# A change to a kernel

A Trainium2 kernel in raw Bass. Each change is traced through the code before it is run; then its result is given, and at the end why.

## The kernel

This version passes the check below. Parts that the changes do not touch are left out, as marked.

~~~python
from contextlib import ExitStack
import concourse.bass as bass
from concourse import mybir
ALU = mybir.AluOpType
ACT = mybir.ActivationFunctionType
AX = mybir.AxisListType
F32 = mybir.dt.float32
F16 = mybir.dt.float16
I32 = mybir.dt.int32
P = 128
HI, LO = 0, 1
PASSES = ((HI, HI), (LO, HI), (HI, LO))
SX = 8.0
SWB = 8.0
SH0 = SX * SWB
SW = 64.0
SWC = 32.0
SH1 = SX * SWC
SA = 512.0
LORA_SCALE = 2.0
EPS_TOPK = 1e-6
FAR = 1e30
def build_program(nc, cond_row, cond_er, xT, x, wc, mask, bias0, router, w0, wbase, bias1, lora_a, lora_b,
                  gate, w1, out):
    _, KT, N = xT.shape
    D = KT * P
    B = cond_er.shape[1]
    G = wc.shape[1]
    E = gate.shape[2]
    S = N // B
    NT = N // P
    TPB = S // P
    PAIRS = E // 2
    PW = 2 * D
    NEXP, WE = w1.shape[1:]
    FT = 3
    F = (WE - FT * D) // (2 * KT)
    FS = [min(P, F - P * f) for f in range(FT)]
    SHARED = NEXP - E
    FLAT = NEXP * WE
    NP = NT
    PIECE = FLAT // NP
    K_TOP = 2
# ... lines 44 to 50 stand in the diff
    with ExitStack() as ctx:
        def sb(name, shape, dt, where=ctx):
            return where.enter_context(nc.sbuf_tensor(name, shape, dt))
        def sem(name):
            return ctx.enter_context(nc.semaphore(name))
        def flat(ap):
            return ap.rearrange("p a b -> p (a b)")
        xs = sb("xs", [P, NT, 2, KT, P], F16)
        hs = sb("hs", [P, 2, KT, N], F16)
        x1 = sb("x1", [P, NT, D], F32)
        w1s = sb("w1s", [P, 2, FLAT], F16)
        wls = sb("wls", [P, B, 2, KT, D], F16)
# ... lines 63 to 65 left out
        ercol = sb("ercol", [P, B], F32)
        b_in = sb("b_in", [P, 2, KT], F32)
        b_sc = sb("b_sc", [P, 2, KT], F32)
        ident = sb("ident", [P, P], F32)
        ident16 = sb("ident16", [P, P], F16)
        before = sb("before", [P, P], F16)
        ones16 = sb("ones16", [P, P], F16)
        zrow = sb("zrow", [P, 2 * D], F16)
        rank_e = sb("rank_e", [P, E], F32)
# ... lines 75 to 80 stand in the diff
        coef = sb("coef", [P, NT, E], F32)
        sel16 = sb("sel16", [P, 2 * NT, E], F16)
        st = sb("st", [P, 9, NT], F32)
        M1, K1, M2, SUM, S2, REC, BIAS, W1, W2 = (st[:, i, :] for i in range(9))
# ... lines 85 to 87 left out
        idx = sb("idx", [P, 2, NT], I32)
# ... lines 89 to 91 left out
        exp_warm = sb("exp_warm", [1, 1], F32)
        l0 = ExitStack()
        w0s = sb("w0s", [P, 2, KT, E * D], F16, l0)
# ... lines 95 to 100 left out
        second = ExitStack()
        piece = sb("piece", [P, 2, PIECE], F32, second)
        la = sb("la", [P, D], F32, second)
        lb = sb("lb", [P, D], F32, second)
        lbw = sb("lbw", [P, 2, D], F32, second)
        wb_in = sb("wb_in", [P, KT * D], F32, second)
        wl = sb("wl", [P, 2, KT * D], F32, second)
# ... lines 108 to 111 left out
        acts = sb("acts", [P, 2, FT, 2, S], F16)
        rows = sb("rows", [P, 2, 2 * D], F16)
        rT = sb("rT", [P, 2, 2, KT, P], F16)
# ... lines 115 to 128 stand in the diff
                 "s_ra s_rx s_rg s_ru s_rsil s_rprod s_rhi s_rlo s_rc s_rcx s_rd s_ry s_cmb").split()
        sm = {n: sem(n) for n in names}
        s_wc = [sem(f"s_wc{c}") for c in range(4)]
        s_xin = [sem(f"s_xin{c}") for c in range(B)]
        s_w0in = [sem(f"s_w0in{c}") for c in range(PAIRS)]
# ... lines 134 to 140 stand in the diff
            o = e * WE + k * 2 * F + g * F + f * P
            return w1s[:, hl, o:o + FS[f]]
        def w_dn(hl, e, f):
            o = e * WE + KT * 2 * F + f * D
# ... lines 145 to 150 stand in the diff
            return not isinstance(i, int) or i >= 2
        def landed(i, par):
# ... lines 153 to 163 left out
        def _(sp):
# ... lines 165 to 195 left out
            def step(s, par):
                if known(s + 4):
                    sp.wait_ge(sm["s_ra"], s + 3)
                    load(s + 4, par)
                if known(s - 1):
                    sp.wait_ge(sm["s_ry"], s)
                    sp.dma_start(slot_out[bass.ds((s - 1) * P, P), :], yb[:, 1 - par]).then_inc(s_yst[1 - par], 16)
            sp.wait_ge(sm["s_scat"], 16 * K_TOP * NT)
# ... lines 204 to 214 stand in the diff
            def link(ins):
                done[0] += 1
                ins.then_inc(sm["s_pool"], 1)
                pool.wait_ge(sm["s_pool"], done[0])
# ... lines 219 to 242 left out
            for i in range(NP):
                pool.wait_ge(sm["s_pcsc"], i + 1)
                nc.gpsimd.tensor_tensor(w1s[:, LO, i * PIECE:(i + 1) * PIECE], piece[:, i % 2],
                                        w1s[:, HI, i * PIECE:(i + 1) * PIECE], ALU.subtract).then_inc(sm["s_pclo"], 1)
            pool.wait_ge(sm["s_zero"], 16)
            pool.wait_ge(sm["s_idx"], 1)
            pool.wait_ge(sm["s_rows"], NT)
            for t in range(NT):
                for k in range(K_TOP):
                    pool.indirect_dma_start(slot_rows, bass.IndirectOffsetOnAxis(idx[:, k, t:t + 1], 0),
                                            xs[:, t].rearrange("p a k n -> p (a k n)"), None).then_inc(sm["s_scat"], 16)
# ... lines 254 to 264 stand in the diff
                for o in range(KT):
                    i = layer * B * KT + c * KT + o
                    act.wait_ge(sm["s_h"], i + 1)
                    nc.scalar.activation(hs[:, HI, o, c * S:(c + 1) * S], bank[4 + i % 2][:], ACT.Identity,
                                         bias=b_sc[:, layer, o:o + 1]).then_inc(sm["s_hhi"], 1)
            def x_hi(c):
                act.wait_ge(s_xin[c], 16)
                nc.scalar.activation(chunk(c, HI), x_in[:, c % 2].rearrange("p k (t n) -> p k t n", n=P), ACT.Copy,
                                     scale=SX).then_inc(sm["s_xhi"], 1)
# ... lines 274 to 306 left out
            w0_hi(0)
            h_hi(0, 2)
# ... lines 309 to 359 stand in the diff
                act.wait_ge(sm["s_gu"], i + 1)
                if i >= 2:
# ... lines 362 to 373 stand in the diff
                    act.wait_ge(sm["s_rg"], i + 1)
                    if again(i):
                        act.wait_ge(sm["s_rprod"], i - 1)
                    nc.scalar.activation(sil[:, q, 0:F], bank[2 * q][:, 0:F], ACT.Silu,
                                         scale=1.0 / (SH1 * SW)).then_inc(sm["s_rsil"], 1)
# ... lines 379 to 381 left out
                    nc.scalar.activation(ract[:, q, HI], prod[:, q, 0:F], ACT.Copy).then_inc(sm["s_rhi"], 1)
                i = s - 1
                if known(i):
                    act.wait_ge(sm["s_rd"], i + 1)
# ... lines 386 to 395 stand in the diff
            done = [0]
            def link(ins):
                done[0] += 1
                ins.then_inc(sm["s_dve"], 1)
                dve.wait_ge(sm["s_dve"], done[0])
            def h_lo(layer, c):
                for o in range(KT):
                    i = layer * B * KT + c * KT + o
                    dve.wait_ge(sm["s_hhi"], i + 1)
                    nc.vector.scalar_tensor_tensor(hs[:, LO, o, c * S:(c + 1) * S], bank[4 + i % 2][:],
                                                   b_sc[:, layer, o:o + 1], hs[:, HI, o, c * S:(c + 1) * S],
                                                   ALU.add, ALU.subtract).then_inc(sm["s_hlo"], 1)
# ... lines 408 to 419 left out
            nc.vector.tensor_scalar(b_sc[:, 1], b_in[:, 1], SH1, None, ALU.mult).then_inc(sm["s_bsc"], 1)
# ... lines 421 to 438 left out
            nc.vector.scalar_tensor_tensor(rs[:, :, LO].rearrange("p a k e -> p a (k e)"),
                                           rin[:].rearrange("p a k e -> p a (k e)"), SW,
                                           rs[:, :, HI].rearrange("p a k e -> p a (k e)"),
                                           ALU.mult, ALU.subtract).then_inc(sm["s_rsp"], 1)
            masked(2)
            wb_lo(1)
            masked(3)
            h_lo(0, 0)
# ... lines 447 to 534 stand in the diff
                link(nc.vector.tensor_scalar(cnt[:], bank[6][:, NT * E:NT * E + E], float(P - 1), None, ALU.add))
                link(nc.vector.tensor_scalar(cnt[:], cnt[:], 7, None, ALU.arith_shift_right))
                link(nc.vector.tensor_copy(scan[:, 0, PAD:], cnt[:]))
                for i, d in enumerate((1, 2, 4)):
                    a, b = scan[:, i % 2], scan[:, (i + 1) % 2]
                    link(nc.vector.tensor_tensor(b[:, PAD:], a[:, PAD:], a[:, PAD - d:PAD - d + E], ALU.add))
                upto = scan[:, 1, PAD:]
                link(nc.vector.tensor_tensor(base[:], upto, cnt[:], ALU.subtract))
                link(nc.vector.scalar_tensor_tensor(t2[:], per_expert(base[:]), float(P), rank, ALU.mult, ALU.add))
                link(nc.vector.tensor_tensor(t1[:], oh1[:], t2[:], ALU.mult))
                link(nc.vector.tensor_reduce(W1, t1[:], AX.X, ALU.add))
# ... lines 546 to 551 stand in the diff
                link(nc.vector.tensor_scalar(tef[:], tef[:], float(E - 1), float(WE), ALU.min, ALU.mult))
                link(nc.vector.tensor_scalar(te[:], tef[:], float(SHARED * WE), None, ALU.add))
                for n, first_tile in enumerate((2, 3, 5, 6)):
# ... lines 555 to 563 stand in the diff
                dve.wait_ge(sm["s_sil"], i + 1)
                if i >= 2:
                    dve.wait_ge(sm["s_alo"], i - 1)
                    dve.wait_ge(sm["s_ahi"], i - 1)
                nc.vector.scalar_tensor_tensor(prod[0:M, i % 2], bank[2 * (i % 2) + 1][0:M],
                                               SA / (SH1 * SW), sil[0:M, i % 2], ALU.mult,
                                               ALU.mult).then_inc(sm["s_prod"], 1)
# ... lines 571 to 598 stand in the diff
                    dve.wait_ge(sm["s_rc"], i + 1)
                    if again(i):
# ... lines 601 to 607 left out
                if known(i):
# ... lines 609 to 611 left out
                    nc.vector.tensor_copy(rT[:, par].rearrange("p a k n -> p (a k n)").bitcast(F32),
                                          bank[4][:, 0:D]).then_inc(sm["s_rx"], 1)
                i = s + 1
                if known(i):
                    dve.wait_ge(sm["s_ru"], i + 1)
                    dve.wait_ge(sm["s_rsil"], i + 1)
                    nc.vector.scalar_tensor_tensor(prod[:, q, 0:F], bank[2 * q + 1][:, 0:F], SA / (SH1 * SW),
                                                   sil[:, q, 0:F], ALU.mult, ALU.mult).then_inc(sm["s_rprod"], 1)
# ... lines 620 to 636 stand in the diff
                for i, (l, r) in enumerate(terms):
                    mm = nc.tensor.matmul(out_ap, l, r, start=(i == 0), stop=(i == len(terms) - 1))
                if s is not None:
                    mm.then_inc(sm[s], 1)
                return mm
            for g in range(G):
                if g % 2 == 0:
                    pe.wait_ge(s_wc[g // 2], 16)
                for b in range(2):
                    pe.wait_ge(sm["s_diag"], 2 * g + b + 1)
                    mm = nc.tensor.matmul(bank[6 + b][:], diag[:, b, g], wc_in[:, g], start=(g == 0), stop=(g == G - 1))
# ... lines 648 to 657 left out
            def logits(layer, c):
                pe.wait_ge(sm["s_hlo"], (layer * B + c + 1) * KT)
                for t in range(c * TPB, (c + 1) * TPB):
# ... lines 661 to 667 stand in the diff
                pe.wait_ge(sm["s_wblo"], c + 1)
                project(0, c)
                if c >= 1:
# ... lines 671 to 684 stand in the diff
                    if t >= c * TPB + 2:
                        pe.wait_ge(sm["s_rows"], t - 1)
                    for a in range(2):
                        for k in range(KT):
                            o = (a * KT + k) * P
                            mm = nc.tensor.transpose(bank16[4 + t % 2][:, o:o + P], hs[:, a, k, t * P:(t + 1) * P],
# ... lines 691 to 746 stand in the diff
                mm.then_inc(sm["s_gu"], 1)
            def ranks():
                pe.wait_ge(sm["s_sel"], 1)
                sel = sel16[:].rearrange("p t e -> p (t e)")
                nc.tensor.matmul(bank[6][:, 0:NT * E], before[:], sel[:, NT * E:], start=True, stop=False)
                for d in range(1, NT):
                    nc.tensor.matmul(bank[6][:, 0:NT * E], ones16[:], sel[:, (NT - d) * E:(2 * NT - d) * E],
                                     start=False, stop=(d == NT - 1))
                for t in range(NT, 2 * NT):
                    mm = nc.tensor.matmul(bank[6][:, NT * E:NT * E + E], ones16[:], sel[:, t * E:(t + 1) * E],
# ... lines 757 to 770 stand in the diff
                    skip_runtime_bounds_check_because="the table's entries are clamped where it is made")[1]
            def step(s, par, down_at, gate_at):
                q = 1 - par
                i = s + 2
                if known(i):
# ... lines 776 to 778 left out
                    for a in range(2):
                        for k in range(KT):
                            o = (a * KT + k) * P
                            mm = nc.tensor.transpose(bank16[4][:, o:o + P], rows[:, par, o:o + P], ident16[:])
# ... lines 783 to 792 left out
                if known(i):
                    pe.wait_ge(sm["s_rlo"], i + 1)
                    for f in range(FT):
                        for a in range(2):
                            o = (2 * f + a) * P
                            mm = nc.tensor.transpose(bank16[5][0:FS[f], o:o + P],
                                                     ract[:, par, a, f * P:f * P + FS[f]], ident16[:])
                    mm.then_inc(sm["s_rc"], 1)
                i = s + 2
                if known(i):
                    pe.wait_ge(sm["s_rx"], i + 1)
                    for g, done in enumerate(("s_rg", "s_ru")):
# ... lines 805 to 811 stand in the diff
                gate_at = experts(te[0:1, s + 2:s + 3])[0] if known(s + 2) else None
# ... lines 813 to 819 left out
            for s in range(3 + 2 * LOOPS, TILES + 1):
# ... lines 821 to 829 stand in the diff
           L1_cond_W_base, L1_cond_b_base, L1_cond_As, L1_cond_Bs, L1_ffn_gate_w, L1_ffn_exp_gate,
# ... lines 831 to 834 left out
    Bb, S, D = x.shape
    N, KT = Bb * S, D // P
    E, R, _ = L1_cond_As.shape
    F = L1_ffn_exp_gate.shape[2]
# ... lines 839 to 851 left out
    ins = {
        "cond_row": c(cond_8).reshape(1, -1),
        "cond_er": np.ascontiguousarray(np.repeat(c(cond_8).T, R, axis=0)),
        "xT": by_k(tok.T),
        "x": np.ascontiguousarray(tok.reshape(N // P, P, D).transpose(1, 0, 2)),
        "wc": np.ascontiguousarray(c(L0_cond_weight).reshape(E, D, KT, P).transpose(3, 0, 2, 1).reshape(P, E, KT * D)),
# ... lines 858 to 877 left out
~~~

## The check

Each version is built for the chip and then run in the instruction-level simulator with its race detector on. The run must end, and the outputs must be finite and agree with the reference within bounds. A version can fail by a data race, a semaphore race, a deadlock, NaN or inf, wrong values, a read of memory that it has not written, or a refusal by the build. The simulator fills memory that was never written with NaN and refuses most reads of bytes that still belong to an earlier tile.

## Change 1, to the kernel above

~~~diff
--- before.py
+++ after.py
@@ -44,7 +44,10 @@
     TILES = (N * K_TOP + E * (P - 1)) // P
     PAD = E // 2
     LOOPS = (TILES - 5) // 2
+    TWO = NT // 2
     UN = SHARED * B
+    EARLY = B + 1
+    YR = 8
     w1_flat = w1.rearrange("p e w -> p (e w)")
     slot_rows = nc.dram_tensor("slot_rows", (TILES * P, 2 * D), F16).ap()
     slot_out = nc.dram_tensor("slot_out", (TILES * P, D), F32).ap()
@@ -75,6 +78,7 @@
         tile_no = sb("tile_no", [1, TILES, E], F32)
         t1 = sb("t1", [P, NT, E], F32)
         t2 = sb("t2", [P, NT, E], F32)
+        lg = sb("lg", [P, NT, E], F32)
         ex = sb("ex", [P, NT, E], F32)
         oh1 = sb("oh1", [P, NT, E], F32)
         oh2 = sb("oh2", [P, NT, E], F32)
@@ -115,14 +119,14 @@
         ract = sb("ract", [P, 2, 2, F], F16)
         aT = sb("aT", [P, 2, FT, 2, P], F16)
         yb = sb("yb", [P, 2, D], F32)
-        yg = sb("yg", [P, 4, K_TOP, D], F32)
+        yg = sb("yg", [P, YR, K_TOP, D], F32)
         wc_in = x1[:].rearrange("p a b -> p (a b)").rearrange("p (g w) -> p g w", g=G)
         w0_in = [w1s[:, hl, FLAT - 2 * KT * PW:].bitcast(F32).rearrange("p (k w) -> p k w", k=KT) for hl in range(2)]
         diag_at = FLAT - 2 * KT * PW - 2 * 2 * G * P
         diag = w1s[:, HI, diag_at:diag_at + 2 * 2 * G * P].bitcast(F32).rearrange("p (b g m) -> p b g m", b=2, g=G)
         bank = [ctx.enter_context(nc.psum_tensor(f"bank{i}", [P, 512], F32)) for i in range(8)]
         bank16 = [b[:].bitcast(F16) for b in bank]
-        names = ("s_small s_mask s_xm s_bsc s_lbw s_lora s_wacc s_wbhi s_wblo s_xhi s_xsc s_xlo s_diag s_wbp "
+        names = ("s_lg s_small s_mask s_xm s_bsc s_lbw s_lora s_wacc s_wbhi s_wblo s_xhi s_xsc s_xlo s_diag s_wbp "
                  "s_h s_hhi s_hlo s_w0hi s_w0sc s_w0lo s_wlf s_wlhi s_wllo s_log s_dve s_pool s_exp s_exq s_r0 s_ffn "
                  "s_comb s_bias s_tr s_trhi s_trlo s_pchi s_pcsc s_pclo s_gu s_sil s_prod s_ahi s_alo s_dn s_acc "
                  "s_const s_rsp s_out s_lw s_zero s_rt s_rows s_sel s_rank s_idx s_scat s_w12 "
@@ -134,7 +138,7 @@
         s_piece = [sem(f"s_piece{c}") for c in range(NP)]
         s_row = [sem(f"s_row{c}") for c in range(2)]
         s_yst = [sem(f"s_yst{c}") for c in range(2)]
-        s_yg = [sem(f"s_yg{c}") for c in range(4)]
+        s_yg = [sem(f"s_yg{c}") for c in range(YR)]
         SMALL = 16 * 6
         block = ctx.enter_context(nc.Block())
         def w_gu(hl, e, k, g, f):
@@ -145,6 +149,10 @@
             return w1s[0:FS[f], hl, o:o + D]
         def chunk(c, hl):
             return xs[:, c * TPB:(c + 1) * TPB, hl].rearrange("p t k n -> p k t n")
+        def down_bank(u, q):
+            return bank[4 + (q if u >= 2 else q % 2)]
+        def turned():
+            return bank[6][:, 0:2 * D].rearrange("p (t k n) -> p t k n", t=2, k=KT)
         def known(i):
             return not isinstance(i, int) or 0 <= i < TILES
         def again(i):
@@ -204,11 +212,11 @@
             load(0, 0)
             load(1, 1)
             run_tiles(sp, step, 4)
-            for b in range(B):
-                sp.wait_ge(sm["s_acc"], (UN - B + b + 1) * TPB)
-                sp.wait_ge(sm["s_cmb"], (b + 1) * TPB * K_TOP)
-                sp.dma_start(out[:, b * TPB:(b + 1) * TPB], x1[:, b * TPB:(b + 1) * TPB]).then_inc(sm["s_out"], 16)
-            sp.wait_ge(sm["s_out"], 16 * B)
+            for t in range(0, NT, 2):
+                sp.wait_ge(sm["s_acc"], (UN - B) * TPB + t + 2)
+                sp.wait_ge(sm["s_cmb"], (t + 2) * K_TOP)
+                sp.dma_start(out[:, t:t + 2], x1[:, t:t + 2]).then_inc(sm["s_out"], 16)
+            sp.wait_ge(sm["s_out"], 16 * TWO)
         @block.gpsimd
         def _(pool):
             done = [0]
@@ -254,11 +262,11 @@
             pool.wait_ge(s_yst[0], 16 * ((TILES + 1) // 2))
             pool.wait_ge(s_yst[1], 16 * (TILES // 2))
             for t in range(NT):
-                if t >= 4:
-                    pool.wait_ge(sm["s_cmb"], (t - 3) * K_TOP)
+                if t >= YR:
+                    pool.wait_ge(sm["s_cmb"], (t - YR + 1) * K_TOP)
                 for k in range(K_TOP):
-                    pool.indirect_dma_start(yg[:, t % 4, k], None, slot_out,
-                                            bass.IndirectOffsetOnAxis(idx[:, k, t:t + 1], 0)).then_inc(s_yg[t % 4], 16)
+                    pool.indirect_dma_start(yg[:, t % YR, k], None, slot_out,
+                                            bass.IndirectOffsetOnAxis(idx[:, k, t:t + 1], 0)).then_inc(s_yg[t % YR], 16)
         @block.scalar
         def _(act):
             def h_hi(layer, c):
@@ -309,51 +317,53 @@
             w0_hi(1)
             h_hi(0, 3)
             nc.scalar.activation(exp_warm[:], ident[0:1, 0:1], ACT.Exp)
-            def exps(layer):
-                scale = 1.0 / (SH0 * SW) if layer == 0 else 1.0 / (SH1 * SW)
-                act.wait_ge(sm["s_exq"], layer + 1)
-                nc.scalar.activation(ex[:], ex[:], ACT.Exp, scale=scale).then_inc(sm["s_exp"], 1)
-            exps(0)
+            def exps(n, tiles, scale):
+                act.wait_ge(sm["s_exq"], n + 1)
+                nc.scalar.activation(ex[:, tiles], ex[:, tiles], ACT.Exp, scale=scale).then_inc(sm["s_exp"], 1)
+            exps(0, slice(0, NT // 2), 1.0 / (SH0 * SW))
             w0_hi(2)
             w0_hi(3)
             act.wait_ge(sm["s_xm"], 16)
             act.wait_ge(sm["s_r0"], 1)
             def add_bias(t):
                 nc.scalar.activation(x1[:, t], x1[:, t], ACT.Identity, bias=BIAS[:, t:t + 1]).then_inc(sm["s_bias"], 1)
-            def tr_hi(t):
-                act.wait_ge(sm["s_tr"], t + 1)
-                nc.scalar.activation(xs[:, t, HI], bank[6][:, 0:D].rearrange("p (k n) -> p k n", k=KT), ACT.Copy,
-                                     scale=SX).then_inc(sm["s_trhi"], 1)
+            def tr_hi(m):
+                act.wait_ge(sm["s_tr"], m + 1)
+                nc.scalar.activation(xs[:, 2 * m:2 * m + 2, HI], turned(), ACT.Copy, scale=SX).then_inc(sm["s_trhi"], 1)
             def copy_rows(c):
                 for t in range(c * TPB, (c + 1) * TPB):
                     act.wait_ge(sm["s_rt"], t + 1)
                     nc.scalar.activation(xs[:, t].rearrange("p a k n -> p (a k n)"), bank16[4 + t % 2][:, 0:2 * D],
                                          ACT.Copy).then_inc(sm["s_rows"], 1)
+            def split_piece(i):
+                act.wait_ge(s_piece[i], 16)
+                nc.scalar.activation(w1s[:, HI, i * PIECE:(i + 1) * PIECE], piece[:, i % 2], ACT.Copy,
+                                     scale=SW).then_inc(sm["s_pchi"], 1)
+                act.wait_ge(sm["s_pchi"], i + 1)
+                nc.scalar.activation(piece[:, i % 2], piece[:, i % 2], ACT.Copy, scale=SW).then_inc(sm["s_pcsc"], 1)
+            def wl_hi(b):
+                act.wait_ge(sm["s_wlf"], b + 1)
+                nc.scalar.activation(flat(wls[:, b, HI]), wl[:, b % 2], ACT.Copy).then_inc(sm["s_wlhi"], 1)
             add_bias(0)
             add_bias(1)
-            for t in range(NT):
-                if t + 2 < NT:
-                    add_bias(t + 2)
-                act.wait_ge(s_piece[t], 16)
-                nc.scalar.activation(w1s[:, HI, t * PIECE:(t + 1) * PIECE], piece[:, t % 2], ACT.Copy,
-                                     scale=SW).then_inc(sm["s_pchi"], 1)
-                act.wait_ge(sm["s_pchi"], t + 1)
-                nc.scalar.activation(piece[:, t % 2], piece[:, t % 2], ACT.Copy, scale=SW).then_inc(sm["s_pcsc"], 1)
-                if t >= 1:
-                    tr_hi(t - 1)
-                if 1 <= t <= B:
-                    b = t - 1
-                    act.wait_ge(sm["s_wlf"], b + 1)
-                    nc.scalar.activation(flat(wls[:, b, HI]), wl[:, b % 2], ACT.Copy).then_inc(sm["s_wlhi"], 1)
-                if t > TPB and t % TPB == 1:
-                    h_hi(1, t // TPB - 1)
-                if t > TPB and t % TPB == 3:
-                    copy_rows(t // TPB - 1)
-            tr_hi(NT - 1)
-            h_hi(1, B - 1)
-            nc.scalar.activation(exp_warm[:], ident[0:1, 0:1], ACT.Exp)
-            exps(1)
-            copy_rows(B - 1)
+            for m in range(TWO):
+                if m == 1:
+                    exps(1, slice(NT // 2, NT), 1.0 / (SH0 * SW))
+                if m == 3:
+                    act.wait_ge(sm["s_r0"], 2)
+                if m + 1 < TWO:
+                    add_bias(2 * m + 2)
+                    add_bias(2 * m + 3)
+                split_piece(2 * m)
+                if m >= 1:
+                    tr_hi(m - 1)
+                if m >= 3 and m % 2 == 1:
+                    copy_rows(m // 2 - 1)
+                if m < B:
+                    wl_hi(m)
+                split_piece(2 * m + 1)
+                if m >= 2 and m % 2 == 0:
+                    h_hi(1, m // 2 - 1)
             def shared_act(i):
                 u, f = i // FT, i % FT
                 M = FS[f]
@@ -362,12 +372,20 @@
                     act.wait_ge(sm["s_prod"], i - 1)
                 nc.scalar.activation(sil[0:M, i % 2], bank[2 * (i % 2)][0:M], ACT.Silu,
                                      scale=1.0 / (SH1 * SW)).then_inc(sm["s_sil"], 1)
+                if i == 1:
+                    tr_hi(TWO - 1)
+                if i == 2:
+                    h_hi(1, B - 1)
+                if i == 3:
+                    copy_rows(B - 1)
                 act.wait_ge(sm["s_prod"], i + 1)
                 if f == 0 and u >= 2:
                     act.wait_ge(sm["s_dn"], (u - 1) * TPB)
                 nc.scalar.activation(acts[0:M, u % 2, f, HI], prod[0:M, i % 2], ACT.Copy).then_inc(sm["s_ahi"], 1)
-            for i in range(B * FT):
+            for i in range(EARLY * FT):
                 shared_act(i)
+            nc.scalar.activation(exp_warm[:], ident[0:1, 0:1], ACT.Exp)
+            exps(2, slice(0, NT), 1.0 / (SH1 * SW))
             def step(s, par):
                 i, q = s + 1, 1 - par
                 if known(i):
@@ -386,10 +404,10 @@
                     if again(i):
                         act.wait_ge(s_yst[q], landed(i - 2, q))
                     nc.scalar.activation(yb[:, q], bank[6 + q][:, 0:D], ACT.Copy).then_inc(sm["s_ry"], 1)
-            act.wait_ge(sm["s_prod"], B * FT)
+            act.wait_ge(sm["s_prod"], EARLY * FT)
             run_tiles(act, step, 1)
             act.wait_ge(sm["s_rprod"], TILES)
-            for i in range(B * FT, UN * FT):
+            for i in range(EARLY * FT, UN * FT):
                 shared_act(i)
         @block.vector
         def _(dve):
@@ -447,88 +465,114 @@
             wb_lo(2)
             h_lo(0, 1)
             wb_lo(3)
-            h_lo(0, 2)
-            h_lo(0, 3)
-            def each(a):
-                return a.unsqueeze(2).to_broadcast([P, NT, E])
+            def each(a, tiles):
+                return a[:, tiles].unsqueeze(2).to_broadcast([P, tiles.stop - tiles.start, E])
             def per_expert(a):
                 return a.unsqueeze(1).to_broadcast([P, NT, E])
-            def top(src, best, onehot, after=None):
-                link(nc.vector.tensor_reduce(best, src, AX.X, ALU.max))
-                if after is not None:
-                    after()
-                link(nc.vector.tensor_tensor(t1[:], src, each(best), ALU.is_equal))
-                link(nc.vector.tensor_tensor(t1[:], t1[:], per_expert(rank_e[:]), ALU.mult))
-                link(nc.vector.tensor_reduce(K1, t1[:], AX.X, ALU.max))
-                link(nc.vector.tensor_tensor(onehot[:], t1[:], each(K1), ALU.is_equal))
-            def route(layer):
-                lg = bank[6 + layer][:, 0:NT * E].rearrange("p (t e) -> p t e", t=NT)
-                dve.wait_ge(sm["s_log"], layer + 1)
-                if layer == 0:
-                    dve.wait_ge(sm["s_const"], 1)
-                top(lg, M1, oh1, lambda: nc.vector.tensor_tensor(ex[:], lg, each(M1), ALU.subtract)
-                    .then_inc(sm["s_exq"], 1))
-                link(nc.vector.scalar_tensor_tensor(t2[:], oh1[:], -FAR, lg, ALU.mult, ALU.add))
-                top(t2[:], M2, oh2)
+            def top(src, best, onehot, tiles):
+                h = tiles.stop - tiles.start
+                link(nc.vector.tensor_reduce(best[:, tiles], src, AX.X, ALU.max))
+                link(nc.vector.tensor_tensor(t1[:, tiles], src, each(best, tiles), ALU.is_equal))
+                link(nc.vector.tensor_tensor(t1[:, tiles], t1[:, tiles],
+                                             rank_e[:].unsqueeze(1).to_broadcast([P, h, E]), ALU.mult))
+                link(nc.vector.tensor_reduce(K1[:, tiles], t1[:, tiles], AX.X, ALU.max))
+                link(nc.vector.tensor_tensor(onehot[:, tiles], t1[:, tiles], each(K1, tiles), ALU.is_equal))
+            def largest(tiles):
+                top(lg[:, tiles], M1, oh1, tiles)
+                nc.vector.tensor_tensor(ex[:, tiles], lg[:, tiles], each(M1, tiles), ALU.subtract).then_inc(sm["s_exq"], 1)
+            def second(tiles):
+                link(nc.vector.scalar_tensor_tensor(t2[:, tiles], oh1[:, tiles], -FAR, lg[:, tiles], ALU.mult, ALU.add))
+                top(t2[:, tiles], M2, oh2, tiles)
+                link(nc.vector.tensor_tensor(t1[:, tiles], oh1[:, tiles], oh2[:, tiles], ALU.add))
+            def shares0(half, tiles):
+                dve.wait_ge(sm["s_exp"], half + 1)
+                link(nc.vector.tensor_tensor(t1[:, tiles], ex[:, tiles], t1[:, tiles], ALU.mult))
+                link(nc.vector.tensor_reduce(S2[:, tiles], t1[:, tiles], AX.X, ALU.add))
+                link(nc.vector.tensor_reduce(SUM[:, tiles], ex[:, tiles], AX.X, ALU.add))
+                link(nc.vector.scalar_tensor_tensor(S2[:, tiles], SUM[:, tiles], EPS_TOPK, S2[:, tiles], ALU.mult, ALU.add))
+                link(nc.vector.reciprocal(REC[:, tiles], S2[:, tiles]))
+                link(nc.vector.tensor_scalar(REC[:, tiles], REC[:, tiles], 1.0 / (SH0 * SW), None, ALU.mult))
+                link(nc.vector.tensor_tensor(coef[:, tiles], t1[:, tiles], each(REC, tiles), ALU.mult))
+                link(nc.vector.tensor_tensor(t1[:, tiles], t1[:, tiles], coef[:, tiles], ALU.mult))
+                link(nc.vector.tensor_reduce(S2[:, tiles], t1[:, tiles], AX.X, ALU.add))
+                link(nc.vector.reciprocal(SUM[:, tiles], SUM[:, tiles]))
+                nc.vector.scalar_tensor_tensor(BIAS[:, tiles], S2[:, tiles], SH0 * SW, SUM[:, tiles], ALU.mult,
+                                               ALU.mult).then_inc(sm["s_r0"], 1)
+            def take_logits(layer, half, tiles):
+                dve.wait_ge(sm["s_log"], 4 if layer else half + 1)
+                at = bank[6 + layer][:, tiles.start * E:tiles.stop * E].rearrange("p (t e) -> p t e", e=E)
+                ins = nc.vector.tensor_copy(lg[:, tiles], at)
+                ins.then_inc(sm["s_lg"], 1)
+                dve.wait_ge(sm["s_lg"], 2 * layer + half + 1)
+            HALVES = [slice(0, NT // 2), slice(NT // 2, NT)]
+            ALL = slice(0, NT)
+            dve.wait_ge(sm["s_const"], 1)
+            take_logits(0, 0, HALVES[0])
+            h_lo(0, 2)
+            largest(HALVES[0])
+            h_lo(0, 3)
+            second(HALVES[0])
+            take_logits(0, 1, HALVES[1])
+            shares0(0, HALVES[0])
+            def tr_lo(m):
+                dve.wait_ge(sm["s_trhi"], m + 1)
+                nc.vector.scalar_tensor_tensor(xs[:, 2 * m:2 * m + 2, LO], turned(), SX, xs[:, 2 * m:2 * m + 2, HI],
+                                               ALU.mult, ALU.subtract).then_inc(sm["s_trlo"], 1)
+            def lora_scaled(b):
+                if b >= 2:
+                    dve.wait_ge(sm["s_lora"], b - 1)
+                nc.vector.tensor_scalar(lbw[:, b % 2], lb[:], ercol[:, b:b + 1], LORA_SCALE * SWC, ALU.mult,
+                                        ALU.mult).then_inc(sm["s_lbw"], 1)
+            dve.wait_ge(sm["s_lw"], 48)
+            lora_scaled(0)
+            for m in range(TWO):
+                if m < B:
+                    dve.wait_ge(sm["s_lora"], m + 1)
+                    if m >= 2:
+                        dve.wait_ge(sm["s_wllo"], m - 1)
+                    nc.vector.scalar_tensor_tensor(wl[:, m % 2], wb_in[:], SWC, bank[7][:], ALU.mult,
+                                                   ALU.add).then_inc(sm["s_wlf"], 1)
+                    if m + 1 < B:
+                        lora_scaled(m + 1)
+                dve.wait_ge(sm["s_bias"], 2 * m + 2)
+                for j in range(PAIRS):
+                    n = 2 * (m * PAIRS + j)
+                    for h in range(2):
+                        e = 2 * j + h
+                        for a in range(2):
+                            t = 2 * m + a
+                            if h == 0:
+                                dve.wait_ge(sm["s_ffn"], n + a + 1)
+                            if e:
+                                dve.wait_ge(sm["s_comb"], 2 * n + 2 * h + a - 1)
+                            nc.vector.scalar_tensor_tensor(x1[:, t], bank[(n + a) % 4][:, h * D:(h + 1) * D],
+                                                           coef[:, t, e:e + 1], x1[:, t], ALU.mult,
+                                                           ALU.add).then_inc(sm["s_comb"], 1)
+                if m >= 1:
+                    tr_lo(m - 1)
+                if m < B:
+                    dve.wait_ge(sm["s_wlhi"], m + 1)
+                    nc.vector.tensor_tensor(flat(wls[:, m, LO]), wl[:, m % 2], flat(wls[:, m, HI]),
+                                            ALU.subtract).then_inc(sm["s_wllo"], 1)
+                if m == 0:
+                    largest(HALVES[1])
+                if m == 1:
+                    second(HALVES[1])
+                if m == 2:
+                    shares0(1, HALVES[1])
+                if m >= 2 and m % 2 == 0:
+                    h_lo(1, m // 2 - 1)
+            def shares1():
+                dve.wait_ge(sm["s_exp"], 3)
                 link(nc.vector.tensor_tensor(t1[:], oh1[:], oh2[:], ALU.add))
-                if layer == 1:
-                    nc.vector.tensor_copy(sel16[:, NT:], t1[:]).then_inc(sm["s_sel"], 1)
-                dve.wait_ge(sm["s_exp"], layer + 1)
                 link(nc.vector.tensor_tensor(t1[:], ex[:], t1[:], ALU.mult))
                 link(nc.vector.tensor_reduce(S2, t1[:], AX.X, ALU.add))
-                if layer == 0:
-                    link(nc.vector.tensor_reduce(SUM, ex[:], AX.X, ALU.add))
-                    link(nc.vector.scalar_tensor_tensor(S2, SUM, EPS_TOPK, S2, ALU.mult, ALU.add))
-                    link(nc.vector.reciprocal(REC, S2))
-                    link(nc.vector.tensor_tensor(coef[:], t1[:], each(REC), ALU.mult))
-                    link(nc.vector.tensor_tensor(t1[:], t1[:], coef[:], ALU.mult))
-                    link(nc.vector.tensor_reduce(S2, t1[:], AX.X, ALU.add))
-                    link(nc.vector.reciprocal(SUM, SUM))
-                    nc.vector.tensor_tensor(BIAS, S2, SUM, ALU.mult).then_inc(sm["s_r0"], 1)
-                    link(nc.vector.tensor_scalar(coef[:], coef[:], 1.0 / (SH0 * SW), None, ALU.mult))
-                else:
-                    link(nc.vector.reciprocal(REC, S2))
-                    link(nc.vector.tensor_scalar(REC, REC, 1.0 / (SA * SW), None, ALU.mult))
-                    link(nc.vector.tensor_tensor(coef[:], t1[:], each(REC), ALU.mult))
-            route(0)
-            def tr_lo(t):
-                dve.wait_ge(sm["s_trhi"], t + 1)
-                nc.vector.scalar_tensor_tensor(xs[:, t, LO], bank[6][:, 0:D].rearrange("p (k n) -> p k n", k=KT),
-                                               SX, xs[:, t, HI], ALU.mult, ALU.subtract).then_inc(sm["s_trlo"], 1)
-            for t in range(NT):
-                if t < B:
-                    if t == 0:
-                        dve.wait_ge(sm["s_lw"], 48)
-                    if t >= 2:
-                        dve.wait_ge(sm["s_lora"], t - 1)
-                    nc.vector.tensor_scalar(lbw[:, t % 2], lb[:], ercol[:, t:t + 1], LORA_SCALE * SWC, ALU.mult,
-                                            ALU.mult).then_inc(sm["s_lbw"], 1)
-                dve.wait_ge(sm["s_bias"], t + 1)
-                for j in range(PAIRS):
-                    dve.wait_ge(sm["s_ffn"], t * PAIRS + j + 1)
-                    for h in range(2):
-                        e = 2 * j + h
-                        if e:
-                            dve.wait_ge(sm["s_comb"], t * E + e)
-                        nc.vector.scalar_tensor_tensor(x1[:, t], bank[j][:, h * D:(h + 1) * D], coef[:, t, e:e + 1],
-                                                       x1[:, t], ALU.mult, ALU.add).then_inc(sm["s_comb"], 1)
-                if t >= 1:
-                    tr_lo(t - 1)
-                if 1 <= t <= B:
-                    b = t - 1
-                    dve.wait_ge(sm["s_lora"], b + 1)
-                    if b >= 2:
-                        dve.wait_ge(sm["s_wllo"], b - 1)
-                    nc.vector.scalar_tensor_tensor(wl[:, b % 2], wb_in[:], SWC, bank[7][:], ALU.mult,
-                                                   ALU.add).then_inc(sm["s_wlf"], 1)
-                    dve.wait_ge(sm["s_wlhi"], b + 1)
-                    nc.vector.tensor_tensor(flat(wls[:, b, LO]), wl[:, b % 2], flat(wls[:, b, HI]),
-                                            ALU.subtract).then_inc(sm["s_wllo"], 1)
-                if t > TPB and t % TPB == 1:
-                    h_lo(1, t // TPB - 1)
-            tr_lo(NT - 1)
-            h_lo(1, B - 1)
-            route(1)
+                link(nc.vector.reciprocal(REC, S2))
+                link(nc.vector.tensor_scalar(REC, REC, 1.0 / (SA * SW), None, ALU.mult))
+                link(nc.vector.tensor_tensor(coef[:], t1[:], each(REC, ALL), ALU.mult))
+                for k, (oh, w) in enumerate(((oh1, W1), (oh2, W2))):
+                    link(nc.vector.tensor_tensor(t1[:], oh[:], coef[:], ALU.mult))
+                    link(nc.vector.tensor_reduce(w, t1[:], AX.X, ALU.add))
             def slots():
                 rank = bank[6][:, 0:NT * E].rearrange("p (t e) -> p t e", t=NT)
                 dve.wait_ge(sm["s_rank"], 1)
@@ -546,6 +590,7 @@
                 link(nc.vector.tensor_tensor(t1[:], oh2[:], t2[:], ALU.mult))
                 link(nc.vector.tensor_reduce(W2, t1[:], AX.X, ALU.add))
                 nc.vector.tensor_copy(idx[:], st[:, 7:9]).then_inc(sm["s_idx"], 1)
+            def tile_experts():
                 link(nc.vector.tensor_tensor(tile_no[:], tile_no[:],
                                              scan[0:1, 1, PAD:].unsqueeze(1).to_broadcast([1, TILES, E]), ALU.is_ge))
                 link(nc.vector.tensor_reduce(tef[:], tile_no[:], AX.X, ALU.add))
@@ -555,9 +600,6 @@
                     tiles = te[:, first_tile:first_tile + 2 * LOOPS - 1:2]
                     ins = nc.vector.tensor_copy(te4[:, :, n], tiles)
                 ins.then_inc(sm["s_idx"], 1)
-                for k, (oh, w) in enumerate(((oh1, W1), (oh2, W2))):
-                    link(nc.vector.tensor_tensor(t1[:], oh[:], coef[:], ALU.mult))
-                    link(nc.vector.tensor_reduce(w, t1[:], AX.X, ALU.add))
             def shared_dve(i):
                 u, f = i // FT, i % FT
                 M = FS[f]
@@ -571,28 +613,43 @@
                 dve.wait_ge(sm["s_ahi"], i + 1)
                 nc.vector.tensor_tensor(acts[0:M, u % 2, f, LO], prod[0:M, i % 2], acts[0:M, u % 2, f, HI],
                                         ALU.subtract).then_inc(sm["s_alo"], 1)
-            def accumulate(u):
+            def accumulate(u, combined=0):
+                if combined:
+                    dve.wait_ge(sm["s_cmb"], combined * K_TOP)
                 for q in range(TPB):
                     i = u * TPB + q
                     t = (u % B) * TPB + q
                     dve.wait_ge(sm["s_dn"], i + 1)
-                    nc.vector.scalar_tensor_tensor(x1[:, t], bank[4 + i % 2][:, 0:D], 1.0 / (SA * SW), x1[:, t],
+                    nc.vector.scalar_tensor_tensor(x1[:, t], down_bank(u, q)[:, 0:D], 1.0 / (SA * SW), x1[:, t],
                                                    ALU.mult, ALU.add).then_inc(sm["s_acc"], 1)
-            def combine(c):
-                for t in range(c * TPB, (c + 1) * TPB):
-                    dve.wait_ge(s_yg[t % 4], 16 * K_TOP * (t // 4 + 1))
+            def combine(tiles, units):
+                dve.wait_ge(sm["s_acc"], units * TPB)
+                for t in tiles:
+                    dve.wait_ge(s_yg[t % YR], 16 * K_TOP * (t // YR + 1))
                     for k, w in enumerate((W1, W2)):
                         if k:
                             dve.wait_ge(sm["s_cmb"], t * K_TOP + k)
-                        nc.vector.scalar_tensor_tensor(x1[:, t], yg[:, t % 4, k], w[:, t:t + 1], x1[:, t],
+                        nc.vector.scalar_tensor_tensor(x1[:, t], yg[:, t % YR, k], w[:, t:t + 1], x1[:, t],
                                                        ALU.mult, ALU.add).then_inc(sm["s_cmb"], 1)
-            for i in range(B * FT):
+            for i in range(EARLY * FT):
                 shared_dve(i)
+                if i == 0:
+                    tr_lo(TWO - 1)
                 if i == 1:
-                    slots()
+                    h_lo(1, B - 1)
+                if i == 2:
+                    take_logits(1, 0, ALL)
+                    largest(ALL)
+                if i == 3:
+                    second(ALL)
+                    nc.vector.tensor_copy(sel16[:, NT:], t1[:]).then_inc(sm["s_sel"], 1)
                 if i >= FT and i % FT == 1:
                     accumulate(i // FT - 1)
-            accumulate(B - 1)
+                if i == 4:
+                    slots()
+                if i == 5:
+                    tile_experts()
+            accumulate(EARLY - 1)
             def step(s, par):
                 i, q = s - 1, 1 - par
                 if known(i):
@@ -620,17 +677,18 @@
                     dve.wait_ge(sm["s_rhi"], i + 1)
                     nc.vector.tensor_tensor(ract[:, q, LO], prod[:, q, 0:F], ract[:, q, HI],
                                             ALU.subtract).then_inc(sm["s_rlo"], 1)
-            dve.wait_ge(sm["s_ahi"], B * FT)
+            dve.wait_ge(sm["s_ahi"], EARLY * FT)
             run_tiles(dve, step, 2)
-            for i in range(B * FT, UN * FT):
+            shares1()
+            for i in range(EARLY * FT, UN * FT):
                 shared_dve(i)
-                if i % FT == 1:
-                    u = i // FT - 1
-                    if u >= B:
-                        accumulate(u)
-                        combine(u % B)
-            combine(B - 1)
-            accumulate(UN - 1)
+                u = i // FT - 1
+                n = i - EARLY * FT - 1
+                if i % FT == 1 and u >= EARLY:
+                    accumulate(u, 2 * n)
+                if n >= 0:
+                    combine(range(2 * n, 2 * n + 2), u + (i % FT >= 1))
+            accumulate(UN - 1, NT)
         @block.tensor
         def _(pe):
             def group(out_ap, terms, s=None):
@@ -661,7 +719,7 @@
                     mm = group(bank[6 + layer][:, t * E:(t + 1) * E],
                                [(hs[:, a, k, t * P:(t + 1) * P], rs[:, layer, b, k, :])
                                 for k in range(KT) for a, b in PASSES])
-                if c == B - 1:
+                if c % 2 == 1:
                     mm.then_inc(sm["s_log"], 1)
             for c in range(B):
                 pe.wait_ge(sm["s_xlo"], c + 1)
@@ -671,14 +729,20 @@
                     if c == 1:
                         pe.wait_ge(sm["s_rsp"], 2)
                         pe.wait_ge(sm["s_wacc"], 3)
+                    if c == 3:
+                        pe.wait_ge(sm["s_lg"], 1)
                     logits(0, c - 1)
             logits(0, B - 1)
-            def transposes(t):
-                pe.wait_ge(sm["s_comb"], (t + 1) * E)
-                if t >= 1:
-                    pe.wait_ge(sm["s_trlo"], t)
-                for k in range(KT):
-                    mm = nc.tensor.transpose(bank[6][:, k * P:(k + 1) * P], x1[:, t, k * P:(k + 1) * P], ident[:])
+            def transposes(m):
+                pe.wait_ge(sm["s_comb"], (m + 1) * 2 * E)
+                if m == 0:
+                    pe.wait_ge(sm["s_lg"], 2)
+                else:
+                    pe.wait_ge(sm["s_trlo"], m)
+                for a in range(2):
+                    for k in range(KT):
+                        o = (a * KT + k) * P
+                        mm = nc.tensor.transpose(bank[6][:, o:o + P], x1[:, 2 * m + a, k * P:(k + 1) * P], ident[:])
                 mm.then_inc(sm["s_tr"], 1)
             def token_rows(c):
                 for t in range(c * TPB, (c + 1) * TPB):
@@ -691,56 +755,60 @@
                                                      ident16[:])
                     mm.then_inc(sm["s_rt"], 1)
             def layer1_input(c):
-                pe.wait_ge(sm["s_trlo"], (c + 1) * TPB)
+                pe.wait_ge(sm["s_trlo"], (c + 1) * TPB // 2)
                 pe.wait_ge(sm["s_wllo"], c + 1)
                 if c >= 1:
                     pe.wait_ge(sm["s_rows"], c * TPB)
                 project(1, c)
-            for t in range(NT):
-                for j in range(PAIRS):
-                    if t == 0:
-                        pe.wait_ge(sm["s_w0lo"], j + 1)
-                    else:
-                        pe.wait_ge(sm["s_comb"], (t - 1) * E + 2 * j + 2)
-                    group(bank[j][:], [(hs[:, a, k, t * P:(t + 1) * P], w0s[:, b, k, j * PW:(j + 1) * PW])
-                                       for k in range(KT) for a, b in PASSES], "s_ffn")
-                if t >= 1:
-                    transposes(t - 1)
-                if 1 <= t <= B:
-                    b = t - 1
-                    pe.wait_ge(sm["s_lbw"], b + 1)
-                    if b >= 1:
-                        pe.wait_ge(sm["s_wlf"], b)
+            for m in range(TWO):
+                if m < B:
+                    pe.wait_ge(sm["s_lbw"], m + 1)
+                    if m >= 1:
+                        pe.wait_ge(sm["s_wlf"], m)
                     for k in range(KT):
-                        mm = nc.tensor.matmul(bank[7][:, k * D:(k + 1) * D], la[:, k * P:(k + 1) * P], lbw[:, b % 2],
+                        mm = nc.tensor.matmul(bank[7][:, k * D:(k + 1) * D], la[:, k * P:(k + 1) * P], lbw[:, m % 2],
                                               start=True, stop=True)
                     mm.then_inc(sm["s_lora"], 1)
-                if t > TPB:
-                    c = t // TPB - 1
-                    if t % TPB == 1:
-                        layer1_input(c)
-                    if t % TPB == 2:
-                        logits(1, c)
-                    if t % TPB == 3:
-                        token_rows(c)
-            transposes(NT - 1)
-            layer1_input(B - 1)
-            logits(1, B - 1)
-            token_rows(B - 1)
+                for j in range(PAIRS):
+                    if m == 0:
+                        pe.wait_ge(sm["s_w0lo"], j + 1)
+                    for a in range(2):
+                        n = 2 * (m * PAIRS + j) + a
+                        if n >= 4:
+                            pe.wait_ge(sm["s_comb"], 2 * (n - a - 4) + 3 + a)
+                        t = 2 * m + a
+                        group(bank[n % 4][:], [(hs[:, x, k, t * P:(t + 1) * P], w0s[:, y, k, j * PW:(j + 1) * PW])
+                                               for k in range(KT) for x, y in PASSES], "s_ffn")
+                    if j == 1 and m >= 1:
+                        transposes(m - 1)
+                    if j == 2 and m >= 3 and m % 2 == 1:
+                        if m == 3:
+                            pe.wait_ge(sm["s_wlf"], B)
+                        logits(1, m // 2 - 1)
+                        token_rows(m // 2 - 1)
+                if m >= 2 and m % 2 == 0:
+                    layer1_input(m // 2 - 1)
             def down(u):
                 e = u // B
                 pe.wait_ge(sm["s_alo"], (u + 1) * FT)
                 for q in range(TPB):
                     i = u * TPB + q
-                    if i >= 2:
-                        pe.wait_ge(sm["s_acc"], i - 1)
-                    group(bank[4 + i % 2][:, 0:D], [(acts[0:FS[f], u % 2, f, a, q * P:(q + 1) * P], w_dn(b, e, f))
+                    if u < 2:
+                        if i >= 2:
+                            pe.wait_ge(sm["s_acc"], i - 1)
+                    elif u == 2:
+                        pe.wait_ge(sm["s_acc"], min(i - 1, 2 * TPB))
+                    else:
+                        pe.wait_ge(sm["s_acc"], i + 1 - TPB)
+                    group(down_bank(u, q)[:, 0:D], [(acts[0:FS[f], u % 2, f, a, q * P:(q + 1) * P], w_dn(b, e, f))
                                                     for f in range(FT) for a, b in PASSES], "s_dn")
             def gate_up(i):
                 u, f = i // FT, i % FT
                 c, e = u % B, u // B
                 if i >= 2:
                     pe.wait_ge(sm["s_prod"], i - 1)
+                else:
+                    pe.wait_ge(sm["s_comb"], NT * E - 4 + 4 * i)
                 for g in range(2):
                     mm = group(bank[2 * (i % 2) + g][0:FS[f]], [(w_gu(a, e, k, g, f), hs[:, b, k, c * S:(c + 1) * S])
                                                                for k in range(KT) for a, b in PASSES])
@@ -757,14 +825,23 @@
                                           start=(t == NT), stop=(t == 2 * NT - 1))
                 mm.then_inc(sm["s_rank"], 1)
             pe.wait_ge(sm["s_pclo"], NP)
-            pe.wait_ge(sm["s_rows"], NT)
-            for i in range(B * FT):
+            for i in range(EARLY * FT):
                 gate_up(i)
+                if i == 0:
+                    transposes(TWO - 1)
                 if i == 1:
+                    layer1_input(B - 1)
+                if i == 2:
+                    logits(1, B - 1)
+                if i == 3:
+                    token_rows(B - 1)
+                if i >= FT and i % FT == 1:
+                    if i == FT + 1:
+                        pe.wait_ge(sm["s_rows"], NT)
+                    down(i // FT - 1)
+                if i == 4:
                     ranks()
-                if i >= FT and i % FT == 1:
-                    down(i // FT - 1)
-            down(B - 1)
+            down(EARLY - 1)
             def experts(ap):
                 return nc.values_load_multi_w_load_instructions(
                     ap, engines=(nc.tensor.engine,), min_val=SHARED * WE, max_val=(NEXP - 1) * WE,
@@ -805,7 +882,7 @@
                         group(bank[2 * par + g][:, 0:F],
                               [(rT[:, par, a, k], w1s[:, b, bass.ds(gate_at + (k * 2 + g) * F, F)])
                                for k in range(KT) for a, b in PASSES], done)
-            pe.wait_ge(sm["s_acc"], B * TPB)
+            pe.wait_ge(sm["s_acc"], EARLY * TPB)
             pe.wait_ge(sm["s_idx"], 2)
             def single(s, par):
                 down_at = experts(te[0:1, s - 1:s])[0] if known(s - 1) else None
@@ -821,9 +898,9 @@
                 single(s, s % 2)
             pe.wait_ge(sm["s_rcx"], TILES)
             pe.wait_ge(sm["s_rprod"], TILES)
-            for i in range(B * FT, UN * FT):
+            for i in range(EARLY * FT, UN * FT):
                 gate_up(i)
-                if i % FT == 1 and i // FT - 1 >= B:
+                if i % FT == 1 and i // FT - 1 >= EARLY:
                     down(i // FT - 1)
             down(UN - 1)
 def kernel(x, cond_8, L0_cond_weight, L0_cond_mask, L0_cond_bias, L0_ffn_router_w, L0_ffn_expert_weights,
~~~

### Trace

1. The diff, hunk by hunk.
   - Constants TWO, EARLY=B+1 and YR=8. New SBUF `lg`; `yg` grows from 4 to 8 slots; new semaphore `s_lg`, and `s_yg` has 8.
   - `down_bank`: banks 4/5 for u<2, banks 4 to 7 after. `turned()`: all of bank 6.
   - SP stores two tiles at a time. Pool gathers through 8 slots.
   - ACT: `exps` by half, paired `tr_hi`, tail work moved into `shared_act`, EARLY units before the routed tiles.
   - DVE: logits copied to `lg`, routing by halves, paired combination, `shares1` after the routed tiles, `combine` in pairs.
   - PE: `s_log` every second chunk, lora first, FFN over banks n%4, paired transposes, tail work inside `gate_up` trips, new `down` waits.

2. Shapes. `bank[7][:]` added to `wb_in` gives KT*D=512, so D=256 and KT=2. `w0_hi(3)` gives E=8. Taking B=4, S=512, NT=16, TPB=4 and SHARED=2, UN=8. `turned()` is 512 fp32, exactly one bank. `lg` adds 512 B and `yg` adds 4*2*256*4=8192 B. `yg` comes after `second` and `l0`, whose closing lines are left out. F and several buffers are not printed, so no total can be formed.

3. Layer 0 logits in bank 6. Could PE write while DVE copies? `s_log` becomes 1 after chunk 1. PE's next bank 6 write is `logits(0, 2)` at c=3, behind `s_lg`≥1. Chunk 3 makes `s_log` 2, and `transposes(0)` waits `s_lg`≥2. Layer 1 gives `s_log` 3 and 4; `take_logits(1, 0, ALL)` waits 4 and then `s_lg` 3. Counts agree. Before copying half 0, DVE has finished `h_lo(0, 1)` and `wb_lo(3)`, so `project(0, 2)` is not starved and no cycle forms.

4. Half routing. `s_exq` takes 1, 2, 3 from three `largest` calls; `exps` 0, 1, 2 wait on these. `t1` of half 1 is made in `second` at m=1 and used at m=2; nothing between writes it. `coef` carries 1/(SH0*SW), and BIAS multiplies by SH0*SW: the same value as before. Tiles 8 and 9 need BIAS half 1: ACT waits `s_r0`≥2 at m=3, while `shares0(1, ...)` runs at DVE m=2 and needs only `exps(1, ...)` from ACT m=1.

5. Paired combination. For base n, the increments are (h0,a0), (h0,a1), (h1,a0), (h1,a1), values 2n+1 to 2n+4. The x1 wait `2*n+2*h+a-1`: h=1, a=0 gives 2n+1, the tile's previous update; h=0, a=1, j>0 gives 2n, the last of base n-2. Bank reuse at n=4 waits 3, at n=5 waits 4: exactly the final reads of banks 0 and 1. At the end, `gate_up(0)` waits 124, which covers n=60,61 (banks 0,1); `gate_up(1)` waits 128, covering banks 2,3.

6. Lora in bank 7, now ahead of the FFN. Was bank 7 still read for layer 0? `project(0, 3)` waits `s_wblo`≥4, so all layer 0 projection weights are finished. `lbw` reuse waits `s_lora`≥b-1, `wl` reuse `s_wllo`≥m-1, and the next matmul `s_wlf`≥m. `logits(1, 0)` at m=3 waits `s_wlf`≥4, which DVE signals at the start of m=3, before combining.

7. Transposes. `transposes(m)` waits `s_comb`≥16(m+1) and `s_trlo`≥m; ACT reads, then DVE after `s_trhi`. At m=2, `layer1_input(0)` needs `s_trlo`≥2: `tr_lo(1)` is in DVE m=2. At m=4 it needs 4: `tr_lo(3)` is there. At m=6, 6. Projected chunks overwrite hs only for tiles whose layer 0 FFN lies earlier in PE order.

8. The interleaved tail, the likeliest cycle. PE: gate_up 0, transposes 7, gate_up 1, input 3, gate_up 2, logits 3, gate_up 3, token rows 3, gate_up 4, down 0, ranks.
   - ACT at i=1 does `tr_hi(7)` after sil and before its `s_prod`≥2 wait. DVE does `tr_lo(7)` after trip 0 and before trip 1. PE has issued gate_up 1 already. It moves.
   - ACT at i=2 does `h_hi(1, 3)` before waiting prod 3; DVE does `h_lo(1, 3)` after trip 1. `project` was issued before gate_up 2.
   - i=3: `copy_rows(3)` needs token rows, which follow gate_up 3, needing prod 2 only. DVE copies logits and selects meanwhile.
   - i=4: down 0 needs `s_acc`≥1; DVE reaches accumulate 0 after trip 4, whose matmuls precede down. ranks then meets `s_sel`=1.

9. Do `acts` or `sil` overwrite live w0s or piece bytes? Their first writes follow `s_gu`≥1. The Trainium skill states that MATMULs complete in program order, so every read of w0s is over; PE also waited `s_pclo`≥NP and `s_comb`≥124, after DVE's last use of `wl`. The late `wls` and `ident` readers use buffers outside those stacks.

10. Down banks. u=2 waits 7, 8, 8, 8. Bank 4 was last used by item 6, so 7 fits; bank 5 by item 7, so 8 fits. Bank 6 was last read in `slots`, which DVE runs between accumulate 0 and accumulate 1, so `s_acc`≥8 covers it. Bank 7 logits were copied at i=2. For u≥3, i-3 means item i-4 is read. After the routed tiles, down 5 uses banks 6/7, which ACT reads for `yb`: `s_alo`≥18 follows ACT's `s_ahi` 18, behind every `s_ry` copy, on an engine the Trainium skill calls strict FIFO.

11. Final loop, i=15 to 23. n runs -1 to 7, so tiles pair up through 14,15. i=16: units 5, `s_acc`≥20. i=19: accumulate(5, 6) touches tiles 4 to 7 after `s_cmb`≥12, then tiles 6,7 wait 24. i=22: accumulate(6, 12) waits 24 combines. The last waits 32. SP asks `s_acc`≥16+t+2, the last unit touching t+1. Gather t=8 reuses slot 0 after `s_cmb`≥2, and its wait is 64.

12. W1/W2 are slot numbers in `slots`, copied to idx, then rewritten by `shares1` with links; the Pool reads only idx. `ex` survives the routed phase and `s_exp`≥3 gates it. SBUF `lg` and `ex` operands are legal on ACT and DVE.

13. Weighing. No open fault appears. The riskiest new access is down 5 writing banks 6/7 after the routed tiles, closed by `pe.wait_ge(sm["s_alo"], (u + 1) * FT)`. The remaining doubt is the unprinted SBUF total. A pass is forecast.

Verdict before the run: it passes the check (chance of passing: 85 in 100).

### Result

The version passed the check.

## Why change 1 passed

A near version produced NaN or inf:

~~~text
NonfiniteError: hs has 12875 nonfinite elements, 19.64569091796875%
~~~

From that version to this one (the hunks that bear on the fault; 5 others are left out):

~~~diff
--- before.py
+++ after.py
@@ -527,4 +527,12 @@
             lora_scaled(0)
             for m in range(TWO):
+                if m < B:
+                    dve.wait_ge(sm["s_lora"], m + 1)
+                    if m >= 2:
+                        dve.wait_ge(sm["s_wllo"], m - 1)
+                    nc.vector.scalar_tensor_tensor(wl[:, m % 2], wb_in[:], SWC, bank[7][:], ALU.mult,
+                                                   ALU.add).then_inc(sm["s_wlf"], 1)
+                    if m + 1 < B:
+                        lora_scaled(m + 1)
                 dve.wait_ge(sm["s_bias"], 2 * m + 2)
                 for j in range(PAIRS):
@@ -544,11 +552,4 @@
                     tr_lo(m - 1)
                 if m < B:
-                    dve.wait_ge(sm["s_lora"], m + 1)
-                    if m >= 2:
-                        dve.wait_ge(sm["s_wllo"], m - 1)
-                    nc.vector.scalar_tensor_tensor(wl[:, m % 2], wb_in[:], SWC, bank[7][:], ALU.mult,
-                                                   ALU.add).then_inc(sm["s_wlf"], 1)
-                    if m + 1 < B:
-                        lora_scaled(m + 1)
                     dve.wait_ge(sm["s_wlhi"], m + 1)
                     nc.vector.tensor_tensor(flat(wls[:, m, LO]), wl[:, m % 2], flat(wls[:, m, HI]),
@@ -779,4 +783,6 @@
                         transposes(m - 1)
                     if j == 2 and m >= 3 and m % 2 == 1:
+                        if m == 3:
+                            pe.wait_ge(sm["s_wlf"], B)
                         logits(1, m // 2 - 1)
                         token_rows(m // 2 - 1)
~~~

The fragile place is bank 7. At m=3 PE puts the last lora product over all 512 columns, and in the same trip, at j=2, `logits(1, 0)` writes columns 0 to 31 of that bank. DVE's `wl` add must read the bank in between. Two edits ensure this. `pe.wait_ge(sm["s_wlf"], B)` holds the logits until the fourth add. The add itself now precedes DVE's combination of the same m; left after it, that wait would close a cycle, because the add would need the j=3 products that PE issues later (not run).

The near version had the add after the combination and no such wait, so the logits landed first. `wl` for b=3 then took values carrying SH1*SW = 16384 into its first 32 columns, and `project(1, 3)` carried them into `hs`. The message fits: 12875 at 19.6457 % means 65536 elements, one [128, 512] write, and 12875 is below 32*512 = 16384. Likely fp16 overflow; the message names neither the pair nor the chunk.

The rule comes from the code: nothing else ordered that read before that overwrite. The Trainium skill says ScalarE, VectorE and TensorE run as independent streams joined only by semaphores. In the passing version the move also orders it: the j=2 group waits `s_comb`≥51, past the add.

The trace in hindsight. The forecast was right. Step 6 decided it: it found `logits(1, 0)` behind `s_wlf`≥4 and the add before the combining, the protection whose absence the near run exposes. It did not show that waiting with the add left late would deadlock. Step 13 called down 5 the riskiest access; its closing line does hold. The assumed SHARED=2 in step 2 rests on left-out shapes, as do steps 10 and 11 where they use UN=8. The pass settles the open SBUF total for the build and the shapes' consistency in the simulator; it settles nothing about the chip.

To carry over. When a change moves work that fills a PSUM bank next to another writer of that bank, find the fill's last reader on the other engine and check both that the second writer waits for it and that the reader does not need work queued behind that wait.
